# A change to a kernel

A Trainium2 kernel in raw Bass. Each change is traced through the code before it is run; then its result is given, and at the end why.

## The inputs

The reference program's inputs, by name, type and shape:

~~~text
x: float32 [64, 64, 256]
ctx_2048: float32 [64, 64, 256]
L0_xattn_q_w: float32 [256, 2048]
L0_xattn_q_b: float32 [2048]
L0_xattn_k_w: float32 [256, 2048]
L0_xattn_k_b: float32 [2048]
L0_xattn_v_w: float32 [256, 2048]
L0_xattn_v_b: float32 [2048]
L0_xattn_ki_w: float32 [256, 2048]
L0_xattn_ki_b: float32 [2048]
L0_xattn_vi_w: float32 [256, 2048]
L0_xattn_vi_b: float32 [2048]
L0_xattn_o_w: float32 [2048, 256]
L0_xattn_o_b: float32 [256]
L0_xattn_nq_s: float32 [2048]
L0_xattn_nkt_s: float32 [2048]
L0_xattn_nki_s: float32 [2048]
L0_ffn_ln_w: float32 [256]
L0_ffn_ln_b: float32 [256]
L0_ffn_W1: float32 [1024, 256]
L0_ffn_b1: float32 [1024]
L0_ffn_W2: float32 [256, 1024]
L0_ffn_b2: float32 [256]
~~~

## The kernel

This version passes the check below. Parts that the changes do not touch are left out, as marked.

~~~python
from contextlib import ExitStack
import concourse.bass as bass
from concourse import mybir
F32 = mybir.dt.float32
F16 = mybir.dt.float16
BF16 = mybir.dt.bfloat16
I32 = mybir.dt.int32
ALU = mybir.AluOpType
ACT = mybir.ActivationFunctionType
AX_X = mybir.AxisListType.X
P = 128
SEQ = 64
DIM = 256
KC = DIM // P
HEADS = 16
HEAD = 128
INNER = HEADS * HEAD
FF = 4 * DIM
FC = FF // P
TILE = 512
BLOCKS = TILE // P
QUAD = 4
GROUP = 32
# ... lines 24 to 29 left out
class Item:
    def __init__(self, value, first=None, last=None):
        self.value = value
        self.first = value if first is None else first
        self.last = self.first if last is None else last
    def __add__(self, k):
        return Item(self.value + k, self.first + k, self.last + k)
    def exists(self, total):
        inside = 0 <= self.first < total
        assert inside == (0 <= self.last < total), "a loop's turns have the same pieces of work"
        return inside
def passes(high_a, low_a, high_b, low_b):
    return ((high_a, high_b), (high_a, low_b), (low_a, high_b))
def build(nc, x, ctx_in, q_w, q_b, ki_w, ki_b, vi_w, vi_b, o_w, o_b, nq_s, nki_s,
# ... lines 44 to 48 left out
    n_blocks = tokens // P
    n_tiles = tokens // TILE
    n_heads = n_tiles * HEADS
    n_pairs = n_heads // 2
    n_quads = n_heads // QUAD
    assert n_quads == n_blocks and BLOCKS == QUAD
    with ExitStack() as keep:
        def sb(name, shape, dt, stack=keep):
            return stack.enter_context(nc.sbuf_tensor(name, shape, dt))
        def sem(name, stack=keep):
            return stack.enter_context(nc.semaphore(name))
# ... lines 60 to 73 left out
        lnw_row = sb("lnw_row", [P, DIM], F32)
        lnb_row = sb("lnb_row", [P, DIM], F32)
# ... lines 76 to 82 left out
        bank = [keep.enter_context(nc.psum_tensor(f"bank{i}", [P, 512], F32)) for i in range(8)]
        setup(nc, locals())
        main(nc, locals())
def quantise_constants(eng, sem, base, amax, expo, add, top):
    eng.wait_ge(sem, base)
    eng.tensor_scalar(expo.bitcast(I32), amax.bitcast(I32), EXPONENT, None, ALU.bitwise_and).then_inc(sem, 1)
    eng.wait_ge(sem, base + 1)
    eng.tensor_scalar(add, expo, ROUNDER, None, ALU.mult).then_inc(sem, 1)
    eng.tensor_scalar(top, expo, LARGEST, None, ALU.mult).then_inc(sem, 1)
# ... lines 92 to 95 left out
def setup(nc, k):
    bank = k["bank"]
    ident, ident_b, vecs = k["ident"], k["ident_b"], k["vecs"]
    with ExitStack() as ctx:
        def sb(name, shape, dt):
            return ctx.enter_context(nc.sbuf_tensor(name, shape, dt))
        def sem(name):
            return ctx.enter_context(nc.semaphore(name))
# ... lines 104 to 111 left out
        add = sb("add", [P, 2, FC * DIM // GROUP], F32)
# ... lines 113 to 120 left out
        loaded = {n: sem(f"loaded_{n}") for n in names}
        w1_loaded, w2_loaded = sem("w1_loaded"), sem("w2_loaded")
        vec_loaded, rows_loaded, norms_loaded = sem("vec_loaded"), sem("rows_loaded"), sem("norms_loaded")
        masks, ones_set = sem("masks"), sem("ones_set")
        vecs_mm, vecs_ready = sem("vecs_mm"), sem("vecs_ready")
        turned, turned_out = sem("turned"), sem("turned_out")
        gram_mm, gram_hi, gram_lo = sem("gram_mm"), sem("gram_hi"), sem("gram_lo")
        row_mm, row_out = sem("row_mm"), sem("row_out")
        obias_mm, obias_out = sem("obias_mm"), sem("obias_out")
        split_hi, split_lo = sem("split_hi"), sem("split_lo")
        scaled = sem("scaled")
        quant = sem("quant")
        ff_turned, ff_out = sem("ff_turned"), sem("ff_out")
# ... lines 134 to 136 left out
        with nc.Block() as block:
            @block.sync
            def _(sp):
# ... lines 140 to 147 left out
            def _(act):
                for row, name in ((nq_row, "nq_s"), (nk_row, "nki_s")):
                    act.dma_start(row[:], k[name].unsqueeze(0).to_broadcast([P, INNER])).then_inc(norms_loaded, 16)
# ... lines 151 to 154 left out
                for row, name in ((ob_row, "o_b"), (k["b1_row"], "b1"), (k["b2_row"], "b2"),
                                  (k["lnw_row"], "ln_w"), (k["lnb_row"], "ln_b")):
                    act.dma_start(row[:], k[name].unsqueeze(0).to_broadcast([P, row.shape[1]])).then_inc(rows_loaded, 16)
# ... lines 158 to 185 left out
                for t in range(4):
                    act.wait_ge(ff_turned, t + 1)
                    src = bank[t % 2][:].bitcast(BF16)
                    dst = k["w1T"][:, t, :] if t < 2 else k["w2T"][:, 4 * (t - 2):4 * (t - 1), :].rearrange("p k n -> p (k n)")
                    act.activation(dst, src, ACT.Identity).then_inc(ff_out, 1)
            @block.gpsimd
            def _(pool):
# ... lines 193 to 210 left out
                for i, n in enumerate(("q", "v", "o", "k")):
                    pool.wait_ge(split_hi, i + 1)
                    pool.tensor_tensor(lows[n][:], raw[n][:], highs[n][:], ALU.subtract).then_inc(split_lo, 1)
                pool.wait_ge(split_lo, 4)
            @block.vector
            def _(dve):
                dve.wait_ge(vecs_mm, 1)
                dve.tensor_copy(vecs[:], bank[7][:, 0:5 * HEADS]).then_inc(vecs_ready, 1)
# ... lines 219 to 223 left out
                def gram_low(order, g):
                    dve.wait_ge(gram_hi, KC * (order + 1))
                    for c in range(KC):
                        dve.tensor_tensor(k["gram_l"][:, g, c, :], bank[2 + c][:, 0:DIM], k["gram_h"][:, g, c, :],
                                          ALU.subtract).then_inc(gram_lo, 1)
                    dve.wait_ge(row_mm, order + 1)
                    dve.tensor_scalar(k["gram_row"][:, g * DIM:(g + 1) * DIM], bank[4][:, 0:DIM], 2.0, None, ALU.mult)
                    dve.tensor_scalar(k["gram_const"][:, g:g + 1], bank[5][:, 0:1], 1.0 / INNER, RMS_EPS,
                                      ALU.mult, ALU.add).then_inc(gram_lo, 1)
                turned_evacuation(0)
                dve.wait_ge(norms_loaded, 32)
                dve.tensor_tensor(nq_row[:], nq_row[:], nk_row[:], ALU.mult).then_inc(scaled, 1)
# ... lines 236 to 240 left out
                for c in range(KC):
                    part = raw["k"][:, c * INNER:(c + 1) * INNER]
                    dve.tensor_tensor(part, part, nq_row[:], ALU.mult).then_inc(scaled, 1)
                gram_low(1, 0)
                hs = lambda i: vecs[:, i * HEADS:(i + 1) * HEADS]
                dve.tensor_tensor(hs(2), hs(2), hs(3), ALU.mult).then_inc(vecs_ready, 1)
                dve.wait_ge(vecs_ready, 2)
                dve.tensor_tensor(hs(1), hs(1), hs(2), ALU.mult).then_inc(vecs_ready, 1)
                dve.wait_ge(obias_mm, 1)
                dve.wait_ge(rows_loaded, 80)
                dve.tensor_tensor(k["out_bias"][:], bank[6][:, 0:DIM], ob_row[:], ALU.add).then_inc(obias_out, 1)
                for i, (w, wq, arrived) in enumerate(((w1_raw, w1_q, w1_loaded), (w2_raw, w2_q, w2_loaded))):
# ... lines 253 to 258 left out
                    dve.tensor_tensor(grouped(w[:]), grouped(w[:]), per_group(add[:, i, :]), ALU.add).then_inc(quant, 1)
                    dve.wait_ge(quant, base + 5)
                    dve.tensor_tensor(grouped(w[:]), grouped(w[:]), per_group(add[:, i, :]), ALU.subtract).then_inc(quant, 1)
# ... lines 262 to 264 left out
            def _(pe):
                pe.wait_ge(masks, 11)
                pe.wait_ge(vec_loaded, 80)
                pe.transpose(bank[7][:, 0:5 * HEADS], vec_rows[:], ident[0:5 * HEADS, 0:5 * HEADS]).then_inc(vecs_mm, 1)
                pe.wait_ge(vecs_ready, 1)
                for order, (n, vec) in enumerate((("k", 1), ("q", 0))):
                    pe.wait_ge(loaded[n], 16)
                    for t in range(n_turns):
                        done = order * (n_turns // 2) + t // 2
                        if done >= 1:
                            pe.wait_ge(row_out if t % 2 == 0 else turned_out, done)
# ... lines 276 to 283 left out
                    if order == 1:
                        pe.wait_ge(gram_lo, KC + 1)
# ... lines 286 to 299 left out
                    if order == 0:
                        pe.wait_ge(gram_hi, KC)
# ... lines 302 to 306 left out
                for t in range(4):
# ... lines 308 to 310 left out
                    dst = bank[t % 2][:].bitcast(BF16)
                    for i in range(8):
                        if t < 2:
                            src = w1_q[:, i * DIM + t * P:i * DIM + (t + 1) * P]
                        else:
                            kk, a = 4 * (t - 2) + i // 2, i % 2
                            src = w2_q[:, a * FF + kk * P:a * FF + (kk + 1) * P]
                        mm = pe.transpose(dst[:, i * P:(i + 1) * P], src, ident_b[:])
                    mm.then_inc(ff_turned, 1)
def main(nc, k):
# ... lines 321 to 324 left out
    vecs, out_bias, b1_row, b2_row, lnw_row, lnb_row = (k[n] for n in (
# ... lines 326 to 329 left out
    n_blocks, n_heads, n_pairs, n_tiles = k["n_blocks"], k["n_heads"], k["n_pairs"], k["n_tiles"]
    bank_s, bank_t, bank_prep, bank_ff = k["bank"][4:]
    with ExitStack() as ctx:
        def sb(name, shape, dt):
            return ctx.enter_context(nc.sbuf_tensor(name, shape, dt))
        def sem(name):
            return ctx.enter_context(nc.semaphore(name))
        def product_bank(j, product):
            return k["bank"][(j + "qvkao".index(product)) % 4]
        xc_h, xc_l = sb("xc_h", [P, BLOCKS, 2 * KC, P], F16), sb("xc_l", [P, BLOCKS, 2 * KC, P], F16)
        next_h, next_l = sb("next_h", [P, BLOCKS, 2 * KC, P], F16), sb("next_l", [P, BLOCKS, 2 * KC, P], F16)
        x_ring = sb("x_ring", [P, RING * DIM], F32)
        c_in = sb("c_in", [P, 2, DIM], F32)
        xn = sb("xn", [P, 2, DIM], F32)
        ln_stats, ln_mv, ln_rstd = sb("ln_stats", [P, 6], F32), sb("ln_mv", [P, 2], F32), sb("ln_rstd", [P, 1], F32)
# ... lines 345 to 359 left out
        f_stats, f_mv, f_rstd = sb("f_stats", [P, 6], F32), sb("f_mv", [P, 2], F32), sb("f_rstd", [P, 1], F32)
        g_stats, g_mv, g_rstd = sb("g_stats", [P, 6], F32), sb("g_mv", [P, 2], F32), sb("g_rstd", [P, 1], F32)
        xb = sb("xb", [P, 4 * DIM], BF16)
        ln_out = sb("ln_out", [P, DIM], F32)
        h_in = sb("h_in", [P, DIM], BF16)
        h_amax, h_expo, h_add, h_top = (sb(n, [P, DIM // GROUP], F32) for n in ("h_amax", "h_expo", "h_add", "h_top"))
        h_tmp = sb("h_tmp", [P, DIM], F32)
        h_q = sb("h_q", [P, DIM], BF16)
        h_T = sb("h_T", [P, DIM], BF16)
        up = sb("up", [P, FF], BF16)
        act_out = sb("act_out", [P, FF], BF16)
        g_amax, g_expo, g_add, g_top = (sb(n, [P, FF // GROUP], F32) for n in ("g_amax", "g_expo", "g_add", "g_top"))
        g_tmp = sb("g_tmp", [P, FF], F32)
        g_q = sb("g_q", [P, FF], BF16)
# ... lines 374 to 377 left out
        zeroed = sem("zeroed")
        x_moved, c_moved = sem("x_moved"), sem("c_moved")
        x_in, c_arr, stored = [sem("x_in0"), sem("x_in1")], [sem("c_in0"), sem("c_in1")], [sem("st0"), sem("st1")]
        q_mm, k_mm, v_mm, s_mm, t_mm, av_mm, o_mm = (sem(n) for n in ("q_mm", "k_mm", "v_mm", "s_mm", "t_mm", "av_mm", "o_mm"))
        q_hi, k_hi, v_hi, av_hi, p_out, exp_done = (sem(n) for n in ("q_hi", "k_hi", "v_hi", "av_hi", "p_out", "exp_done"))
        q_lo, k_lo, v_lo, av_lo, o_added = (sem(n) for n in ("q_lo", "k_lo", "v_lo", "av_lo", "o_added"))
        scored, maxed, summed, inverted = (sem(n) for n in ("scored", "maxed", "summed", "inverted"))
        shift_done, probs_done, probs_hi, probs_lo = (sem(n) for n in ("shift_done", "probs_done", "probs_hi", "probs_lo"))
        xc_mm, gy_mm, fb_mm, fs_mm = (sem(n) for n in ("xc_mm", "gy_mm", "fb_mm", "fs_mm"))
        xc_hi, xc_lo = sem("xc_hi"), sem("xc_lo")
        ln_step, ln_pow, xn_done = sem("ln_step"), sem("ln_pow"), sem("xn_done")
        xres = sem("xres")
        gy_step, rms_pow, diag_done, fb_done, fs_done = (sem(n) for n in ("gy_step", "rms_pow", "diag_done", "fb_done", "fs_done"))
        fa_step, fa_pow, fa2_step, fa2_pow, fq_step = (sem(n) for n in ("fa_step", "fa_pow", "fa2_step", "fa2_pow", "fq_step"))
# ... lines 392 to 399 stand in the diff
            u += ahead
            return at_tile(turn, BLOCKS, u), turn + u // BLOCKS, u % BLOCKS
        def ring(turn, u):
            return x_ring[:, bass.ds((turn.value % (RING // BLOCKS)) * (BLOCKS * DIM) + u * DIM, DIM)]
        def tile_chunk(buf, chunk):
            return buf[:, :, chunk, :]
        def need(eng, semaphore, item, total, per=1, step=None):
            if item.exists(total):
                eng.wait_ge(semaphore, item.value * per + (per if step is None else step))
        def half_count(b, u):
            return b.value * 8 + (16 - 8 * u)
        def prob_halves(parity_, i):
# ... lines 412 to 417 stand in the diff
                    body(Item(lo))
                else:
                    with eng.Fori(lo, hi) as i:
                        body(Item(i, lo, hi - 1))
            for t in range(n_tiles, n_tiles + 2):
                body(Item(t))
        with nc.Block() as block:
            @block.sync
            def _(sp):
                def load(b, turn, u):
                    if not b.exists(n_blocks):
                        return
                    need(sp, gy_step, b + -2, n_blocks, GY_STEPS, 3)
                    need(sp, y_done, b + -RING, n_blocks)
                    rows = bass.ds(b.value * P, P)
                    sp.dma_start(ring(turn, u), x_rows[rows, :]).then_inc(x_in[u % 2], 16)
                    sp.dma_start(c_in[:, u % 2, :], c_rows[rows, :]).then_inc(c_arr[u % 2], 16)
                for b in range(6):
                    load(*block_of(Item(0), 0, b))
                def body(turn):
                    for u in range(BLOCKS):
                        load(*block_of(turn, u, 6))
                        b, _, v = block_of(turn, u, -8)
                        if b.exists(n_blocks):
                            need(sp, y_done, b, n_blocks)
                            sp.dma_start(out_rows[bass.ds(b.value * P, P), :], y_out[:, v % 2, :]).then_inc(stored[v % 2], 16)
# ... lines 444 to 447 left out
            def _(pe):
                def project(dst, w_h, w_l, j, chunk0):
                    for c in range(KC):
                        cols = slice(c * INNER + j * HEAD, c * INNER + (j + 1) * HEAD)
                        for i, (w, t) in enumerate(passes(w_h, w_l, xc_h, xc_l)):
                            mm = pe.matmul(dst[:], w[:, cols], tile_chunk(t, chunk0 + c),
                                           start=c == 0 and i == 0, stop=c == KC - 1 and i == 2)
                    return mm
                def q_project(turn, n, j):
# ... lines 457 to 463 stand in the diff
                        need(pe, av_lo, n + -5, n_heads)
                        project(product_bank(j, "k"), wk_h, wk_l, j, KC).then_inc(k_mm, 1)
                def head_scores(n, pair, odd):
                    if not n.exists(n_heads):
                        return
                    need(pe, q_lo, n, n_heads)
                    need(pe, k_lo, n, n_heads)
                    if not odd:
                        need(pe, scored, pair + -1, n_pairs)
# ... lines 473 to 475 left out
                            mm = pe.matmul(bank_s[:, cols], q[:, odd, b, :], kk[:, cols],
                                           start=not odd and b == 0 and i == 0, stop=bool(odd) and i == 2,
                                           skip_group_check=True)
                    mm.then_inc(s_mm, 1)
                def value_block(turn, n, u, s):
# ... lines 481 to 487 stand in the diff
                        cols = slice(c * INNER + u * QUAD * HEAD, c * INNER + (u + 1) * QUAD * HEAD)
                        for i, (t, w) in enumerate(passes(xc_h, xc_l, wv_h, wv_l)):
                            mm = pe.matmul(bank_v[:], t[:, s, KC + c, :], w[:, cols],
                                           start=c == 0 and i == 0, stop=c == KC - 1 and i == 2)
                    mm.then_inc(v_mm, 1)
                def head_values(n, pair, quad_end, bank_a, u, s):
                    if not n.exists(n_heads):
                        return
                    need(pe, p_out, pair, n_pairs, 2)
                    need(pe, v_lo, quad_end, n_heads)
                    need(pe, o_added, n + -5, n_heads)
                    for b in range(BLOCKS):
# ... lines 500 to 503 left out
                def out_block(n, quad_end, bank_o, quad, s):
                    if not n.exists(n_heads):
                        return
                    need(pe, av_lo, quad_end, n_heads)
# ... lines 508 to 556 left out
                def ff_turn_in(b):
                    if b.exists(n_blocks):
# ... lines 559 to 561 left out
                        dst = bank_ff[:].bitcast(BF16)
# ... lines 563 to 574 left out
                def ff_turn_mid(b):
                    if b.exists(n_blocks):
# ... lines 577 to 579 left out
                        dst = bank_ff[:].bitcast(BF16)
# ... lines 581 to 590 left out
                def body(turn):
                    for j in range(HEADS):
                        u, s = j // QUAD, j % QUAD
                        n = at_tile(turn, HEADS, j)
                        ahead, fresh = block_of(turn, u, 4)[0], block_of(turn, u, -6)[0]
# ... lines 596 to 628 left out
            def _(act):
                def turned_out(j, i):
                    dst, src = prob_halves(((j - 3) // 2) % 2, i)
                    act.activation(dst, src, ACT.Identity).then_inc(p_out, 1)
                def body(turn):
                    for j in range(HEADS):
                        u, s = j // QUAD, j % QUAD
                        n = at_tile(turn, HEADS, j)
                        fresh = block_of(turn, u, -6)[0]
                        if n.exists(n_heads):
                            need(act, q_mm, n, n_heads)
                            half = slice((j % 2) * SEQ, (j % 2 + 1) * SEQ)
                            act.activation(q_h[:, j % 2, :, half], product_bank(j, "q")[:].rearrange("p (b t) -> p b t", t=SEQ),
                                           ACT.Identity, bias=vecs[:, j:j + 1]).then_inc(q_hi, 1)
                        pair = at_tile(turn, 8, (j - 4) // 2)
                        if j % 2 == 0 and pair.exists(n_pairs):
                            turned_out(j - 1, 1)
                        b = fresh + -1
                        if s == 1 and b.exists(n_blocks):
                            need(act, up_done, b, n_blocks, 2)
                            act.activation(act_out[:], up[:], ACT.Gelu_apprx_tanh).then_inc(gelu_done, 1)
                        pair = at_tile(turn, 8, (j - 3) // 2)
                        if j % 2 == 1 and pair.exists(n_pairs):
                            need(act, probs_done, pair, n_pairs)
                            act.activation(probs_h, probs[:], ACT.Identity).then_inc(probs_hi, 1)
                        if n.exists(n_heads):
                            need(act, v_mm, n, n_heads)
                            act.activation(v_h[:, u % 2, s, :], product_bank(j, "v")[:], ACT.Identity).then_inc(v_hi, 1)
# ... lines 657 to 662 stand in the diff
                            act.activation(expd[:], shifted[:], ACT.Exp).then_inc(exp_done, 1)
                        if (n + -4).exists(n_heads):
                            need(act, av_mm, n + -4, n_heads)
                            act.activation(a_h[:, (u - 1) % 2, s, :], product_bank(j, "a")[:], ACT.Identity).then_inc(av_hi, 1)
                        if s == 0:
                            inputs_high(turn, block_of(turn, u, 4)[0], u)
                        b = fresh + -2
# ... lines 670 to 672 left out
                        if s == 3 and fresh.exists(n_blocks):
                            need(act, ft1_mm, fresh, n_blocks)
                            act.activation(h_T[:], bank_ff[:].bitcast(BF16)[:, 0:DIM], ACT.Identity).then_inc(hT_done, 1)
                        pair = at_tile(turn, 8, (j - 3) // 2)
                        if j % 2 == 1 and pair.exists(n_pairs):
                            need(act, t_mm, pair, n_pairs)
                            turned_out(j, 0)
# ... lines 680 to 691 stand in the diff
                def by_batch(ap):
                    return ap[:].rearrange("p (b t) -> p b t", t=SEQ)
                def over_keys(ap):
                    return ap[:].unsqueeze(2).to_broadcast([P, 8, SEQ])
                def inverse_root(dst, src, cols):
                    return pool.tensor_tensor(dst, src, minus_half[:, 0:cols], ALU.pow)
                def ln_power(b):
                    if b.exists(n_blocks):
                        need(pool, ln_step, b, n_blocks, LN_STEPS)
                        inverse_root(ln_rstd[:], ln_mv[:, 1:2], 1).then_inc(ln_pow, 1)
                def rms_power(b):
# ... lines 703 to 713 stand in the diff
                    pool.tensor_tensor(grouped(tmp[:]), grouped(tmp[:]), per_group(add[:]), ALU.subtract).then_inc(step, 1)
                def body(turn):
                    for j in range(HEADS):
                        u, s = j // QUAD, j % QUAD
                        ahead, fresh = block_of(turn, u, 4)[0], block_of(turn, u, -6)[0]
                        pair = at_tile(turn, 8, j // 2 - 1)
                        if j % 2 == 0 and pair.exists(n_pairs):
                            need(pool, maxed, pair, n_pairs)
# ... lines 722 to 727 stand in the diff
                        b = fresh
# ... lines 729 to 734 stand in the diff
                            round_groups(h_tmp, h_in, h_add, b, fq_pool)
                        pair = at_tile(turn, 8, (j - 3) // 2)
                        if j % 2 == 1 and pair.exists(n_pairs):
                            need(pool, probs_hi, pair, n_pairs)
                            pool.tensor_tensor(probs_l, probs[:], probs_h, ALU.subtract).then_inc(probs_lo, 1)
                        if s == 1:
                            rms_power(ahead)
                            ln_power(ahead + 1)
                            b = fresh
                            if b.exists(n_blocks):
                                need(pool, fa2_step, b, n_blocks, FA2_STEPS)
                                inverse_root(g_rstd[:], g_mv[:, 1:2], 1).then_inc(fa2_pow, 1)
                        b = fresh + -1
                        if s == 3 and b.exists(n_blocks):
                            need(pool, gq_step, b, n_blocks, GQ_STEPS)
# ... lines 750 to 756 stand in the diff
                                before = b + -2
                                if before.exists(n_blocks):
                                    pool.wait_ge(stored[u % 2], half_count(before, u % 2))
                                pool.tensor_tensor(y_out[:, u % 2, :], res[:], ring(block_turn, u), ALU.add).then_inc(y_done, 1)
                for t in (q_h, q_l, p_T):
                    pool.memset(t[:].rearrange("p a b c -> p (a b c)") if len(t.shape) == 4
# ... lines 763 to 773 stand in the diff
                def low(dst, src, high, done):
                    dve.tensor_tensor(dst, src, high, ALU.subtract).then_inc(done, 1)
                def ln_block(b, block_turn, u):
                    if b.exists(n_blocks):
                        dve.wait_ge(x_in[u % 2], half_count(b, u % 2))
                        dve.bn_stats(ln_stats[:], ring(block_turn, u)).then_inc(ln_step, 1)
                        need(dve, ln_step, b, n_blocks, LN_STEPS, 1)
                        dve.memset(waiter[:], 0.0)
# ... lines 782 to 803 stand in the diff
                        dve.tensor_tensor(gy[:], bank_prep[:], gram_row[:], ALU.add).then_inc(gy_step, 1)
                        need(dve, gy_step, b, n_blocks, GY_STEPS, 1)
                        for i, src in enumerate((xn, c_in)):
                            half = gy[:, i * DIM:(i + 1) * DIM]
                            dve.tensor_tensor_reduce(half, half, src[:, u % 2, :], 1.0, 0.0, ALU.mult, ALU.add,
                                                     ssq[:, i:i + 1]).then_inc(gy_step, 1)
                        need(dve, gy_step, b, n_blocks, GY_STEPS, 3)
                        need(dve, rms_pow, b + -1, n_blocks)
                        dve.scalar_tensor_tensor(ms[:], ssq[:], 1.0 / INNER, gram_const[:], ALU.mult,
                                                 ALU.add).then_inc(gy_step, 1)
                        need(dve, gy_step, b, n_blocks, GY_STEPS, 4)
                        dve.tensor_scalar(ms[:], ms[:], RMS_EPS, None, ALU.max).then_inc(gy_step, 1)
                def key_diagonal(b):
                    if b.exists(n_blocks):
                        need(dve, rms_pow, b, n_blocks)
                        dve.tensor_scalar(rk_diag[:], diag_of[:], rms[:, 1:2], None, ALU.mult).then_inc(diag_done, 1)
                def factor_block(b):
                    if b.exists(n_blocks):
                        need(dve, fb_mm, b, n_blocks)
                        dve.tensor_scalar(f_block[:], bank_prep[:, 0:SEQ], rms[:, 0:1], float(HEAD) ** -0.5,
                                          ALU.mult, ALU.mult).then_inc(fb_done, 1)
                def factor_store(b, block_turn, u):
                    if b.exists(n_blocks):
                        need(dve, fs_mm, b, n_blocks)
                        at = (block_turn.value % 2) * TILE + u * P
                        dve.tensor_copy(factors[:, bass.ds(at, P)], bank_prep[:, 0:P]).then_inc(fs_done, 1)
                def ff_stats(b, block_turn, u):
                    if b.exists(n_blocks):
                        last = at_tile(block_turn, HEADS, HEADS - QUAD + u)
                        need(dve, o_added, last, n_heads)
                        dve.bn_stats(f_stats[:], ring(block_turn, u)).then_inc(fa_step, 1)
                        need(dve, fa_step, b, n_blocks, FA_STEPS, 1)
                        dve.memset(waiter[:], 0.0)
# ... lines 837 to 873 stand in the diff
                        need(dve, gelu_done, b + -1, n_blocks)
                        cols = slice(half * 512, (half + 1) * 512)
                        dve.tensor_tensor(up[:, cols], bank_ff[:], b1_row[:, cols], ALU.add).then_inc(up_done, 1)
                def ff_mid_constants(b):
                    if b.exists(n_blocks):
                        need(dve, gelu_done, b, n_blocks)
                        need(dve, gq_done, b + -1, n_blocks)
                        dve.tensor_reduce(g_amax[:], grouped(act_out[:]), AX_X, ALU.max,
                                          apply_absolute_value=True).then_inc(gq_step, 1)
                        quantise_constants(dve, gq_step, b.value * GQ_STEPS + 1, g_amax[:], g_expo[:], g_add[:], g_top[:])
                def ff_quantised(b, rounded, tmp, top, dst, done):
                    if b.exists(n_blocks):
                        need(dve, rounded, b, n_blocks, 2)
                        dve.tensor_tensor(grouped(dst[:]), grouped(tmp[:]), per_group(top[:]), ALU.min).then_inc(done, 1)
                def ff_out(b, block_turn, u):
# ... lines 889 to 891 left out
                    dve.tensor_tensor(down[:], bank_ff[:, 0:DIM], b2_row[:], ALU.add).then_inc(out_step, 1)
                    need(dve, out_step, b, n_blocks, OUT_STEPS, 1)
                    need(dve, y_done, b + -1, n_blocks)
                    dve.tensor_tensor(res[:], down[:], xb_block(u), ALU.add).then_inc(out_step, 1)
                def by_batch(ap):
                    return ap[:].rearrange("p (b t) -> p b t", t=SEQ)
                def body(turn):
                    for j in range(HEADS):
                        u, s = j // QUAD, j % QUAD
                        n = at_tile(turn, HEADS, j)
                        ahead, fresh = block_of(turn, u, 4)[0], block_of(turn, u, -6)
                        heads_on = n.exists(n_heads)
                        if heads_on:
                            need(dve, q_hi, n, n_heads)
                            half = slice((j % 2) * SEQ, (j % 2 + 1) * SEQ)
                            dve.scalar_tensor_tensor(q_l[:, j % 2, :, half], by_batch(product_bank(j, "q")), vecs[:, j:j + 1],
                                                     q_h[:, j % 2, :, half], ALU.add, ALU.subtract).then_inc(q_lo, 1)
                        if s == 0:
# ... lines 910 to 920 stand in the diff
                            need(dve, s_mm, n + -1, n_heads)
                            need(dve, fs_done, at_tile(of_tile, BLOCKS, BLOCKS - 1), n_blocks)
                            need(dve, t_mm, pair + -1, n_pairs)
                            dve.tensor_tensor(scores[:], bank_s[:], factors[:, bass.ds((of_tile.value % 2) * TILE, TILE)],
                                              ALU.mult).then_inc(scored, 1)
                            need(dve, scored, pair, n_pairs)
                            dve.tensor_reduce(row_max[:], by_batch(scores), AX_X, ALU.max).then_inc(maxed, 1)
                        if heads_on:
                            need(dve, v_hi, n, n_heads)
                            low(v_l[:, u % 2, s, :], product_bank(j, "v")[:], v_h[:, u % 2, s, :], v_lo)
                            need(dve, k_hi, n, n_heads)
# ... lines 932 to 940 stand in the diff
                        if j % 2 == 0 and pair.exists(n_pairs):
                            need(dve, exp_done, pair, n_pairs)
                            dve.tensor_reduce(row_sum[:], by_batch(expd), AX_X, ALU.add).then_inc(summed, 1)
                            need(dve, summed, pair, n_pairs)
                            dve.reciprocal(row_inv[:], row_sum[:]).then_inc(inverted, 1)
                        if (n + -8).exists(n_heads):
                            need(dve, o_mm, n + -8, n_heads)
                            need(dve, o_added, n + -12, n_heads)
                            need(dve, xres, at_tile(turn if u >= 2 else turn + -1, BLOCKS, s), n_blocks)
                            x_b = ring(turn if u >= 2 else turn + -1, s)
# ... lines 951 to 957 stand in the diff
                            square_sums(ahead, u)
# ... lines 959 to 986 stand in the diff
        'L0_ffn_ln_b', 'L0_ffn_W1', 'L0_ffn_b1', 'L0_ffn_W2', 'L0_ffn_b2']
def kernel(**inputs):
    import numpy as _np
    import concourse.bacc as _bacc
    from concourse import mybir as _mybir
# ... lines 992 to 1003 left out
~~~

## The check

Each version is built for the chip and then run in the instruction-level simulator with its race detector on. The run must end, and the outputs must be finite and agree with the reference within bounds. A version can fail by a data race, a semaphore race, a deadlock, NaN or inf, wrong values, a read of memory that it has not written, or a refusal by the build. The simulator fills memory that was never written with NaN and refuses most reads of bytes that still belong to an earlier tile. The race detector takes semaphore waits and drains, with what follows from them, as order. Queue order serves between TensorE's matmuls and transposes, except in the row-tile case below; on another engine it does not order a compute instruction's write after an earlier compute instruction's read, whatever the distance. It also counts as data races, when nothing orders them, two engines on one PSUM bank and 32-partition quadrant, reads included; two matmuls from different row tiles of one tiling mode into one bank and quadrant; and two Pool instructions in which different Q7 cores both read or both write the same 16 partitions, the cores being counted from each operand's start partition. A wait on an engine's compute instruction covers its earlier compute instructions. Most reads of SBUF or PSUM bytes last written under another tensor's name are refused, padding included.

## Change 1, to the kernel above

~~~diff
--- before.py
+++ after.py
@@ -392,8 +392,9 @@
         ft1_mm, fl1_mm, ft2_mm, fl2_mm = (sem(n) for n in ("ft1_mm", "fl1_mm", "ft2_mm", "fl2_mm"))
         hT_done, up_done, gelu_done, gT_done = (sem(n) for n in ("hT_done", "up_done", "gelu_done", "gT_done"))
         gq_step, gq_pool, gq_done, out_step, y_done = (sem(n) for n in ("gq_step", "gq_pool", "gq_done", "out_step", "y_done"))
-        fq_pool, fq_done = sem("fq_pool"), sem("fq_done")
-        LN_STEPS, GY_STEPS, FA_STEPS, FA2_STEPS, FQ_STEPS, GQ_STEPS, OUT_STEPS = 3, 5, 3, 4, 7, 4, 2
+        fq_pool, fq_done, xb_done, h_done = (sem(n) for n in ("fq_pool", "fq_done", "xb_done", "h_done"))
+        h_step = sem("h_step")
+        LN_STEPS, GY_STEPS, FA_STEPS, FA2_STEPS, FQ_STEPS, GQ_STEPS, OUT_STEPS = 3, 5, 3, 3, 4, 4, 2
         def at_tile(turn, per, k):
             return Item(turn.value * per + k, turn.first * per + k, turn.last * per + k)
         def block_of(turn, u, ahead):
@@ -412,6 +413,12 @@
             rows = slice(i * SEQ, (i + 1) * SEQ)
             src = bank_t[rows, :].bitcast(F16).rearrange("p (m q) -> p m q", q=SEQ)
             return p_T[rows, parity_, :, :, :, i, :].rearrange("p s h b q -> p (s h b) q"), src
+        def xb_block(u):
+            return xb[:, u * DIM:(u + 1) * DIM]
+        def move(eng, copy, dst, src, turn, chunk0, done):
+            if turn.exists(n_tiles):
+                need(eng, xc_lo, at_tile(turn, BLOCKS, BLOCKS - 1), n_blocks)
+                copy(dst[:, :, chunk0:chunk0 + KC, :], src[:, :, chunk0:chunk0 + KC, :]).then_inc(done, 1)
         def turns(eng, body):
             for lo, hi in ((0, 1), (1, 2), (2, 3), (3, n_tiles - 2), (n_tiles - 2, n_tiles - 1), (n_tiles - 1, n_tiles)):
                 if hi - lo == 1:
@@ -457,7 +464,7 @@
                     if n.exists(n_heads):
                         need(pe, v_lo, n + -1, n_heads)
                         if j == 0:
-                            need(pe, x_moved, turn, n_tiles)
+                            need(pe, x_moved, turn, n_tiles, 2)
                         project(product_bank(j, "q"), wq_h, wq_l, j, 0).then_inc(q_mm, 1)
                 def k_project(n, j):
                     if n.exists(n_heads):
@@ -481,7 +488,7 @@
                     if not n.exists(n_heads):
                         return
                     if u == 0 and s == 0:
-                        need(pe, c_moved, turn, n_tiles)
+                        need(pe, c_moved, turn, n_tiles, 2)
                     need(pe, k_lo, n + -1, n_heads)
                     bank_v = product_bank(QUAD * u + s, "v")
                     for c in range(KC):
@@ -657,6 +664,9 @@
                             need(act, k_mm, n, n_heads)
                             act.activation(k_h[:], product_bank(j, "k")[:], ACT.Identity,
                                            bias=vecs[:, HEADS + j:HEADS + j + 1]).then_inc(k_hi, 1)
+                        if j == HEADS - 1:
+                            move(act, act.copy, xc_h, next_h, turn + 1, 0, x_moved)
+                            move(act, act.copy, xc_h, next_h, turn + 1, KC, c_moved)
                         pair = at_tile(turn, 8, j // 2 - 1)
                         if j % 2 == 0 and pair.exists(n_pairs):
                             need(act, shift_done, pair, n_pairs)
@@ -680,12 +690,14 @@
                 def inputs_high(turn, b, u):
                     if b.exists(n_blocks):
                         need(act, xc_mm, b, n_blocks)
-                        need(act, c_moved, turn, n_tiles)
+                        need(act, c_moved, turn, n_tiles, 2)
                         act.activation(next_h[:, u, :, :].rearrange("p s t -> p (s t)"), bank_prep[:],
                                        ACT.Identity).then_inc(xc_hi, 1)
                 act.wait_ge(zeroed, 3)
                 for u in range(BLOCKS):
                     inputs_high(Item(-1), Item(u), u)
+                move(act, act.copy, xc_h, next_h, Item(0), 0, x_moved)
+                move(act, act.copy, xc_h, next_h, Item(0), KC, c_moved)
                 turns(act, body)
             @block.gpsimd
             def _(pool):
@@ -703,11 +715,23 @@
                     if b.exists(n_blocks):
                         need(pool, gy_step, b, n_blocks, GY_STEPS)
                         inverse_root(rms[:], ms[:], 2).then_inc(rms_pow, 1)
-                def residual(b, block_turn, u):
-                    if b.exists(n_blocks):
+                def block_norm(b, block_turn, u):
+                    if b.exists(n_blocks):
+                        need(pool, ln_pow, b, n_blocks)
+                        need(pool, gy_step, b + -2, n_blocks, GY_STEPS, 3)
+                        pool.tensor_scalar(xn[:, u % 2, :], ring(block_turn, u), ln_mv[:, 0:1], ln_rstd[:], ALU.subtract,
+                                           ALU.mult).then_inc(xn_done, 1)
                         need(pool, xn_done, b, n_blocks)
                         x_b = ring(block_turn, u)
                         pool.tensor_tensor(x_b, x_b, out_bias[:], ALU.add).then_inc(xres, 1)
+                def inner_norm(b, u):
+                    need(pool, fa2_pow, b, n_blocks)
+                    pool.tensor_scalar(ln_out[:], xb_block(u), g_mv[:, 0:1], g_rstd[:], ALU.subtract,
+                                       ALU.mult).then_inc(h_step, 1)
+                    need(pool, h_step, b, n_blocks, 2, 1)
+                    pool.tensor_tensor(ln_out[:], ln_out[:], lnw_row[:], ALU.mult).then_inc(h_step, 1)
+                    need(pool, h_step, b, n_blocks, 2)
+                    pool.tensor_tensor(h_in[:], ln_out[:], lnb_row[:], ALU.add).then_inc(h_done, 1)
                 def round_groups(tmp, src, add, b, step):
                     pool.tensor_tensor(grouped(tmp[:]), grouped(src[:]), per_group(add[:]), ALU.add).then_inc(step, 1)
                     need(pool, step, b, n_blocks, 2, 1)
@@ -722,6 +746,9 @@
                             need(pool, probs_lo, pair + -1, n_pairs)
                             pool.tensor_tensor(by_batch(shifted), by_batch(scores), over_keys(row_max),
                                                ALU.subtract).then_inc(shift_done, 1)
+                        if s == 2 and fresh.exists(n_blocks):
+                            inner_norm(fresh, block_of(turn, u, -6)[2])
+                        if j % 2 == 0 and pair.exists(n_pairs):
                             need(pool, inverted, pair, n_pairs)
                             pool.tensor_tensor(by_batch(probs), by_batch(expd), over_keys(row_inv),
                                                ALU.mult).then_inc(probs_done, 1)
@@ -729,6 +756,10 @@
                         if s == 0 and b.exists(n_blocks):
                             need(pool, fa_step, b, n_blocks, FA_STEPS)
                             inverse_root(f_rstd[:], f_mv[:, 1:2], 1).then_inc(fa_pow, 1)
+                            need(pool, fa_pow, b, n_blocks)
+                            _, block_turn, place = block_of(turn, u, -6)
+                            pool.tensor_scalar(xb_block(place), ring(block_turn, place), f_mv[:, 0:1], f_rstd[:],
+                                               ALU.subtract, ALU.mult).then_inc(xb_done, 1)
                         if s == 3 and b.exists(n_blocks):
                             need(pool, fq_step, b, n_blocks, FQ_STEPS)
                             need(pool, fq_done, b + -1, n_blocks)
@@ -750,7 +781,7 @@
                             need(pool, gq_done, b + -1, n_blocks)
                             round_groups(g_tmp, act_out, g_add, b, gq_pool)
                         if s == 3:
-                            residual(*block_of(turn, u, 5))
+                            block_norm(*block_of(turn, u, 5))
                             b, block_turn, _ = block_of(turn, u, -8)
                             if b.exists(n_blocks):
                                 need(pool, out_step, b, n_blocks, OUT_STEPS)
@@ -763,11 +794,11 @@
                                 else t[:].rearrange("p a b c d e f -> p (a b c d e f)"), 0.0).then_inc(zeroed, 1)
                 start = Item(0)
                 ln_power(start)
-                residual(*block_of(start, 0, 0))
+                block_norm(*block_of(start, 0, 0))
                 for u in range(BLOCKS):
                     rms_power(Item(u))
                     ln_power(Item(u + 1))
-                    residual(*block_of(start, u, 1))
+                    block_norm(*block_of(start, u, 1))
                 turns(pool, body)
             @block.vector
             def _(dve):
@@ -782,22 +813,11 @@
                         dve.bn_aggr(ln_mv[:], ln_stats[:]).then_inc(ln_step, 1)
                         need(dve, ln_step, b, n_blocks, LN_STEPS, 2)
                         dve.tensor_scalar(ln_mv[:, 1:2], ln_mv[:, 1:2], LN_EPS, None, ALU.add).then_inc(ln_step, 1)
-                def ln_apply(b, block_turn, u):
-                    if b.exists(n_blocks):
-                        need(dve, ln_pow, b, n_blocks)
-                        x_b = ring(block_turn, u)
-                        dve.tensor_scalar(xn[:, u % 2, :], x_b, ln_mv[:, 0:1], ln_rstd[:], ALU.subtract,
-                                          ALU.mult).then_inc(xn_done, 1)
                 def inputs_low(b, u):
                     if b.exists(n_blocks):
                         need(dve, xc_hi, b, n_blocks)
                         low(next_l[:, u, :, :].rearrange("p s t -> p (s t)"), bank_prep[:],
                             next_h[:, u, :, :].rearrange("p s t -> p (s t)"), xc_lo)
-                def move(turn, chunk0, done):
-                    if turn.exists(n_tiles):
-                        need(dve, xc_lo, at_tile(turn, BLOCKS, BLOCKS - 1), n_blocks)
-                        dve.tensor_copy(xc_h[:, :, chunk0:chunk0 + KC, :], next_h[:, :, chunk0:chunk0 + KC, :])
-                        dve.tensor_copy(xc_l[:, :, chunk0:chunk0 + KC, :], next_l[:, :, chunk0:chunk0 + KC, :]).then_inc(done, 1)
                 def square_sums(b, u):
                     if b.exists(n_blocks):
                         need(dve, gy_mm, b, n_blocks)
@@ -837,37 +857,23 @@
                         dve.bn_aggr(f_mv[:], f_stats[:]).then_inc(fa_step, 1)
                         need(dve, fa_step, b, n_blocks, FA_STEPS, 2)
                         dve.tensor_scalar(f_mv[:, 1:2], f_mv[:, 1:2], LN_EPS, None, ALU.add).then_inc(fa_step, 1)
-                def xb_block(u):
-                    return xb[:, u * DIM:(u + 1) * DIM]
-                def ff_norm(b, block_turn, u):
-                    if b.exists(n_blocks):
-                        need(dve, fa_pow, b, n_blocks)
+                def ff_inner_stats(b, block_turn, u):
+                    if b.exists(n_blocks):
+                        need(dve, xb_done, b, n_blocks)
                         dst = xb_block(u)
-                        dve.tensor_scalar(dst, ring(block_turn, u), f_mv[:, 0:1], f_rstd[:], ALU.subtract,
-                                          ALU.mult).then_inc(fa2_step, 1)
+                        dve.bn_stats(g_stats[:], dst).then_inc(fa2_step, 1)
                         need(dve, fa2_step, b, n_blocks, FA2_STEPS, 1)
-                        dve.bn_stats(g_stats[:], dst).then_inc(fa2_step, 1)
-                        need(dve, fa2_step, b, n_blocks, FA2_STEPS, 2)
                         dve.memset(waiter[:], 0.0)
                         dve.bn_aggr(g_mv[:], g_stats[:]).then_inc(fa2_step, 1)
-                        need(dve, fa2_step, b, n_blocks, FA2_STEPS, 3)
+                        need(dve, fa2_step, b, n_blocks, FA2_STEPS, 2)
                         dve.tensor_scalar(g_mv[:, 1:2], g_mv[:, 1:2], LN_EPS, None, ALU.add).then_inc(fa2_step, 1)
-                def ff_inner_norm(b, block_turn, u):
-                    if b.exists(n_blocks):
-                        need(dve, fa2_pow, b, n_blocks)
-                        dve.tensor_scalar(ln_out[:], xb_block(u), g_mv[:, 0:1], g_rstd[:], ALU.subtract,
-                                          ALU.mult).then_inc(fq_step, 1)
-                        need(dve, fq_step, b, n_blocks, FQ_STEPS, 1)
-                        dve.tensor_tensor(ln_out[:], ln_out[:], lnw_row[:], ALU.mult).then_inc(fq_step, 1)
-                        need(dve, fq_step, b, n_blocks, FQ_STEPS, 2)
-                        dve.tensor_tensor(h_in[:], ln_out[:], lnb_row[:], ALU.add).then_inc(fq_step, 1)
                 def ff_group_constants(b):
                     if b.exists(n_blocks):
-                        need(dve, fq_step, b, n_blocks, FQ_STEPS, 3)
+                        need(dve, h_done, b, n_blocks)
                         need(dve, fq_done, b + -1, n_blocks)
                         dve.tensor_reduce(h_amax[:], grouped(h_in[:]), AX_X, ALU.max,
                                           apply_absolute_value=True).then_inc(fq_step, 1)
-                        quantise_constants(dve, fq_step, b.value * FQ_STEPS + 4, h_amax[:], h_expo[:], h_add[:], h_top[:])
+                        quantise_constants(dve, fq_step, b.value * FQ_STEPS + 1, h_amax[:], h_expo[:], h_add[:], h_top[:])
                 def ff_up_out(b, half):
                     if b.exists(n_blocks):
                         need(dve, fl1_mm, b, n_blocks, 2, half + 1)
@@ -910,11 +916,12 @@
                             factor_store(*block_of(turn, u, 3))
                             ff_up_out(fresh[0] + -1, 0)
                         if s == 1:
-                            ff_norm(*fresh)
+                            ff_inner_stats(fresh[0], *fresh[1:])
                         if s == 3:
                             ff_group_constants(fresh[0])
                         if j == HEADS - 1:
-                            move(turn + 1, 0, x_moved)
+                            need(dve, q_mm, n, n_heads)
+                            move(dve, dve.tensor_copy, xc_l, next_l, turn + 1, 0, x_moved)
                         pair = at_tile(turn, 8, j // 2 - 1)
                         if j % 2 == 0 and pair.exists(n_pairs):
                             of_tile = turn + -1 if j == 0 else turn
@@ -932,9 +939,13 @@
                             dve.scalar_tensor_tensor(k_l[:], product_bank(j, "k")[:], vecs[:, HEADS + j:HEADS + j + 1], k_h[:],
                                                      ALU.add, ALU.subtract).then_inc(k_lo, 1)
                         if j == HEADS - 1:
-                            move(turn + 1, KC, c_moved)
-                        if s == 2:
-                            ff_inner_norm(*fresh)
+                            need(dve, k_mm, n, n_heads)
+                            move(dve, dve.tensor_copy, xc_l, next_l, turn + 1, KC, c_moved)
+                        if s == 1:
+                            ff_quantised(fresh[0] + -2, gq_pool, g_tmp, g_top, g_q, gq_done)
+                        if s == 3:
+                            ff_mid_constants(fresh[0] + -1)
+                            ff_quantised(fresh[0], fq_pool, h_tmp, h_top, h_q, fq_done)
                         if (n + -4).exists(n_heads):
                             need(dve, av_hi, n + -4, n_heads)
                             low(a_l[:, (u - 1) % 2, s, :], product_bank(j, "a")[:], a_h[:, (u - 1) % 2, s, :], av_lo)
@@ -951,7 +962,6 @@
                             dve.tensor_tensor(x_b, product_bank(j, "o")[:, 0:DIM], x_b, ALU.add).then_inc(o_added, 1)
                         if s == 0:
                             inputs_low(ahead, u)
-                            ff_quantised(fresh[0] + -2, gq_pool, g_tmp, g_top, g_q, gq_done)
                             ff_up_out(fresh[0] + -1, 1)
                             ff_stats(*fresh)
                         if s == 1:
@@ -959,28 +969,23 @@
                             ln_block(*block_of(turn, u, 5))
                         if s == 2:
                             key_diagonal(ahead)
-                            ff_mid_constants(fresh[0] + -1)
                             ff_out(*block_of(turn, u, -8))
                         if s == 3:
                             factor_block(ahead)
-                            ln_apply(*block_of(turn, u, 5))
-                            ff_quantised(fresh[0], fq_pool, h_tmp, h_top, h_q, fq_done)
                 dve.wait_ge(zeroed, 3)
                 start = Item(0)
                 ln_block(*block_of(start, 0, 0))
-                ln_apply(*block_of(start, 0, 0))
                 for u in range(BLOCKS):
                     b = Item(u)
                     inputs_low(b, u)
                     ln_block(*block_of(start, u, 1))
                     square_sums(b, u)
-                    ln_apply(*block_of(start, u, 1))
                     key_diagonal(b)
                     factor_block(b)
                     if u < BLOCKS - 1:
                         factor_store(*block_of(start, u, 0))
-                move(start, 0, x_moved)
-                move(start, KC, c_moved)
+                move(dve, dve.tensor_copy, xc_l, next_l, start, 0, x_moved)
+                move(dve, dve.tensor_copy, xc_l, next_l, start, KC, c_moved)
                 turns(dve, body)
 _INS = ['x', 'ctx_2048', 'L0_xattn_q_w', 'L0_xattn_q_b', 'L0_xattn_ki_w', 'L0_xattn_ki_b', 'L0_xattn_vi_w',
         'L0_xattn_vi_b', 'L0_xattn_o_w', 'L0_xattn_o_b', 'L0_xattn_nq_s', 'L0_xattn_nki_s', 'L0_ffn_ln_w',
~~~

### Trace

1. Hunks in order.
 - Semaphores: new `xb_done`, `h_done`, `h_step`; FA2_STEPS 4→3, FQ_STEPS 7→4.
 - `xb_block` and `move` become shared helpers.
 - PE waits on `x_moved` and `c_moved` with per=2.
 - Act: copies `next_h`→`xc_h` at j=15 and at the start; `inputs_high` waits `c_moved` with per=2.
 - Pool: `block_norm` (writes `xn`, then the ring), `inner_norm` (`ln_out`, `h_in`), and the `xb` normalisation at s==0.
 - DVE: loses `ln_apply`, `ff_norm`, `ff_inner_norm` and the `xc_h` copies; gains `ff_inner_stats`.
 - DVE: `ff_quantised(fresh-2)` moves from the end of s==0 to the middle of s==1. `ff_mid_constants` moves from the end of s==2 to the middle of s==3. `ff_quantised(fresh)` moves from the end to the middle of s==3.

2. Counts. FA2: bn_stats 1, bn_aggr 2, add 3. FQ: reduce 1, then `quantise_constants` at base b*4+1 gives expo 2, add 3, top 4. `h_step` is 2 per block and `h_done` 1. All agree with the waits.

3. Can `x_moved`, with two incrementers, be met by the wrong pair? Turn 0 needs 2, turn 1 needs 4. Act's copy for turn t+1 first waits `xc_lo` of block 3 of tile t+1. DVE increments that after its own copy for turn t. A third increment therefore cannot precede the second, and `c_moved` behaves alike. No mixed count.

4. `xc_h` overwritten under PE reads? At j=15 Act has waited `q_mm`, `v_mm` and `k_mm` of n before both copies. DVE waits `q_mm` before the x half of `xc_l`, and `v_hi` and `k_mm` before the context half. For `next_h`, `inputs_high` waits `c_moved` ≥ 2t+2, which covers both engines' copies, the x ones included because they are earlier on each queue. `next_l` is written after `xc_hi`, which follows that wait. Act and DVE may both access SBUF, and the fp16 slices have matching shapes.

5. `block_norm`. Pool reads `ln_mv` for block b; DVE rewrites it in `ln_block(b+1)`. In the loop, `square_sums(ahead)` at s==1 comes first and waits `gy_mm` of b, whose matmul consumes what is made from `xn`; the PE's own `xn_done` wait is in unprinted lines. The ring is updated in place after `need(pool, xn_done, b, n_blocks)`. `xn` reuse waits `gy_step` of b-2 at step 3.

6. `xb` and `f_mv`. Pool waits `fa_step`, computes `f_rstd`, waits `fa_pow`, then writes `xb`. DVE waits `xb_done` at s==1, before the next `ff_stats` rewrites `f_mv` at the next s==0. The slot's old block q-10 was read by `ff_out` two quads earlier, ahead of the `fa_step` now waited. Closed.

7. `inner_norm`. Its three operations are chained by `h_step` 1 and 2. DVE waits `h_done` at s==3, so `g_mv` is free for the next block. Pool waits `fq_step` afterwards, which orders the next `ln_out` write behind the last read. `h_in` is read first by the reduce (covered by `fq_step`) and then by `round_groups` (covered by its inner wait on step 1).

8. Cycles. At s==3 DVE's middle `ff_quantised(fresh)` waits `fq_pool`. Pool reaches that rounding after DVE's early `ff_group_constants` and before its own `probs_hi` wait. `gq_step` comes from DVE just before. At s==1, `gq_pool` of fresh-2 was produced by Pool at the previous s==3. Where PE calls `ff_turn_mid` is not printed.

9. What went with the moved `ff_quantised(fresh-2)`? Formerly at s==0 it stood before `ff_up_out(fresh[0] + -1, 1)`. Its `need(dve, rounded, b, n_blocks, 2)` on `gq_pool` therefore preceded the second `up_done`. Act's GELU waits only `need(act, up_done, b, n_blocks, 2)` and then writes `act_out`. That chain held the write of block b behind Pool's `round_groups(g_tmp, act_out, ...)` read of b-1. Now `gq_pool` is waited at s==1, after `up_done`. Does something else order them?

10. Middle trip, quad q. Pool reads `act_out` (q-8) at s==3 of quad q-1. At s==0 of quad q Pool issues `shift_done`, and Act waits `shift_done` at that j before its GELU at s==1. A wait on a Pool instruction covers its earlier ones, so this trip is ordered.

11. Tail, N = n_blocks. At quad N, j=0, the last pair still exists, so the GELU of N-7 is ordered. At j=1 Act waits `probs_done` of that pair, issued by Pool at j=0. At j=3 of quad N Pool rounds block N-7, reading `act_out`. In quad N+1, j=4, `pair.exists(n_pairs)` is false: no `shift_done` wait. At j=5 Act runs the GELU of N-6, which exists, after `up_done` alone.

12. Could `up_done` of N-6 imply that Pool read through DVE? DVE's last FFN Pool wait is `fq_pool` of N-6 in quad N, s==3. Pool issues that rounding before the `gq_pool` one of N-7, so it does not cover it. In quad N+1, s==0, DVE waits `gelu_done`, `fl1_mm`, `o_mm`, `o_added` and an old `xres`; `xb_done` is waited only at s==1, after both up halves. `ff_out` in quad N waits `y_done` of N-9, from quad N-1. The up product depends on `hT_done`, `ft1_mm` and `fq_done`, thus of Pool's roundings at the latest on `fq_pool`.

13. Could the unprinted Act lines for `fresh + -2` help? In body order they stand after the GELU of the same j. At s==0 of quad N+1 they would wait on a mid transpose that needs `gq_done` of N-7, now made in DVE's s==1 after its `up_done`. `bank_ff` still carries the up halves at that s==0. They give no earlier edge in quad N+1. The same gap returns for later tail blocks.

14. Other effects of the move. `g_tmp` and `g_add` reuse still waits `gq_done`; `g_q` is rewritten after the prior block's `ff_out`. The DVE reduce of `act_out` precedes `up_done` on its own queue, so only Pool's read is exposed.

15. Weighing: counts, copies and norm chains hold. The exposed pair is Act's write of `act_out` against Pool's earlier read in the drain turns, where attention no longer supplies an incidental edge. Values may well come out right by timing, but the detector asks for order. A cycle through unprinted PE lines is possible but less supported. Expected: a data race on `act_out`.

Verdict before the run: it fails with a data race (chance of passing: 12 in 100).

### Result

The version failed with a data race.

~~~text
RaceCondition: Single-core race (core 0)
WRITE(act_out) without proper synchronization with prior op READ(act_out) which is Pool instruction #639, but this WRITE is only synchronized with Pool instructions through #638.
Prior Instruction I-15038 :  PL TensorTensor wait:S[gq_done]>=25 out=[dt.float32@g_tmp_set:[[1024, 128], [1, 1024]]] in=[dt.bfloat16@act_out_set:[[1024, 128], [1, 1024]], dt.float32@g_add_set:[[32, 128], [1, 32], [0, 32]]] op=AluOpType.add  update:S[gq_pool]++1
Current Instruction I-13138 : ACT Activation wait:S[up_done]>=54 out=[dt.bfloat16@act_out_set:[[1024, 128], [1, 1024]]] in=[dt.bfloat16@up_set:[[1024, 128], [1, 1024]], 0, 1, 0] func=ActivationFunctionType.Gelu_apprx_tanh  update:S[gelu_done]++1
~~~

## Trying a fix

Steps 9 and 11 of the trace found it. Act's `up_done` >= 54 is the GELU of block 26; Pool #639, with `gq_done` >= 25, reads block 25's `act_out` first in `round_groups`. Act needs `gq_pool` step 1 of the block before; DVE's moved call can stay.

~~~diff
--- before.py
+++ after.py
@@ -654,4 +654,5 @@
                         if s == 1 and b.exists(n_blocks):
                             need(act, up_done, b, n_blocks, 2)
+                            need(act, gq_pool, b + -1, n_blocks, 2, 1)
                             act.activation(act_out[:], up[:], ACT.Gelu_apprx_tanh).then_inc(gelu_done, 1)
                         pair = at_tile(turn, 8, (j - 3) // 2)
~~~

The first `gq_pool` increment of a block comes from the only Pool instruction that reads `act_out`, so the new wait orders each GELU behind it. That rounding stands in Pool's previous quad and needs only earlier DVE and Act work, so no cycle appears. The count is 2(b-1)+1; the block's second increment follows the counted one, and block b's follow this GELU. The remaining risk is a later tail race or an unprinted PE or Act wait. Chance of passing: 87 in 100.

The patched version passed the check.

The run confirms that this wait cures the fault and brings no cycle, and that the later tail blocks have no further race under the check; the patched version was not run on a chip. It waits for the rounding's first operation only, which is all that reads `act_out`. Moving the `ff_quantised(fresh[0] + -2, ...)` call back before the second `ff_up_out` would mend it too, untested, but would give up a part of the change.

## Why change 1 failed

The deciding rule is the check's: a write needs a chain of semaphore waits or drains from the other engine's last read. Before the change, `ff_quantised(fresh[0] + -2, gq_pool, ...)` stood ahead of the second `up_done`, so that count gave the chain in the drain turns too. The Trainium skill's architecture overview says that engines synchronise only through semaphores, so a chip has the hazard: a late Pool could read the next block's values.

The trace in hindsight. Steps 9 to 12 decided it, and they hold: the moved `gq_pool` wait, the cover by `shift_done` in the middle trips, its loss at "quad N+1, j=4", and the finding that `fq_pool` of N-6 does not cover the later rounding.

Step 13 rested on unprinted Act lines, and step 12's account of the up product partly on unprinted PE lines; the message settles that neither supplied an edge for this pair. The doubt in steps 8 and 15 about a cycle through unprinted PE lines is settled by the passing run, which kept the moved calls in place.

To carry over. When a wait-bearing call moves past a semaphore increment on its queue, list which other engines relied on that increment to cover the wait. Test the reuse in the drain turns as well, where `exists` guards drop the incidental waits that cover it in the middle.
